# A change to a kernel

A Trainium2 kernel in raw Bass for eight cores. Each change is traced through the code before it is run; then its result is given, and at the end why.

## The inputs

From the reference program:

~~~python
kernel_name = 'mk_sandwich_d1_jaxref_4096_a152df'
def setup_inputs(seed: int = 0):
    np.random.seed(seed)
    _w = jnp.asarray
    def _L0_attn_setup():
        import jax, jax.numpy as jnp
        import numpy as np
        BH = 32
        BW = 32
        key = jax.random.key(seed)
        k1, k2, k3, k4 = jax.random.split(key, 4)
        B, S, K, N = (2, 2048, 4096, 4096)
        data = jax.random.normal(k1, (B, S, K), dtype=jnp.float32)
        weight = jax.random.normal(k2, (N, K), dtype=jnp.float32) * 0.02
        bias = jax.random.normal(k3, (N,), dtype=jnp.float32) * 0.02
        Nb, Kb = (N // BH, K // BW)
        block_on = jax.random.uniform(k4, (Nb, Kb)) < 0.3
        mask = jnp.repeat(jnp.repeat(block_on, BH, axis=0), BW, axis=1).astype(jnp.int32)
        return {'data': data, 'mask': mask, 'weight': weight, 'bias': bias}
    _L0_attn_in = _L0_attn_setup()
    def _L0_ffn_setup():
        import jax, jax.numpy as jnp
        import numpy as np
        NUM_EXPERTS = 4
        HIDDEN = 4096
        RANK = 8
        ALPHA = 8.0
        SCALE = ALPHA / RANK
        key = jax.random.key(seed)
        ks = jax.random.split(key, 6)
        B, T, H, E, R = (4, 4096, HIDDEN, NUM_EXPERTS, RANK)
        x = jax.random.normal(ks[0], (B, T, H), dtype=jnp.float32)
        W_up = jax.random.normal(ks[1], (H, H), dtype=jnp.float32) / np.sqrt(H)
        gate_w = jax.random.normal(ks[2], (E, H), dtype=jnp.float32) / np.sqrt(H)
        expert_bias = jnp.zeros((E,), dtype=jnp.float32)
        lora_A = jax.random.normal(ks[3], (E, R, H), dtype=jnp.float32) / np.sqrt(H)
        lora_B = jax.random.normal(ks[4], (E, H, R), dtype=jnp.float32) * 0.01
        return {'x': x, 'W_up': W_up, 'gate_w': gate_w, 'expert_bias': expert_bias, 'lora_A': lora_A, 'lora_B': lora_B}
    _L0_ffn_in = _L0_ffn_setup()
    _d = {
        "L0_attn_data": _L0_attn_in["data"],
        "L0_attn_mask": _L0_attn_in["mask"],
        "L0_attn_weight": _L0_attn_in["weight"],
        "L0_attn_bias": _L0_attn_in["bias"],
        "L0_ffn_W_up": _L0_ffn_in["W_up"],
        "L0_ffn_gate_w": _L0_ffn_in["gate_w"],
        "L0_ffn_expert_bias": _L0_ffn_in["expert_bias"],
        "L0_ffn_lora_A": _L0_ffn_in["lora_A"],
        "L0_ffn_lora_B": _L0_ffn_in["lora_B"],
    }
    _x0 = _d["L0_attn_data"]
    _d["L0_attn_data"] = jax.random.normal(jax.random.fold_in(jax.random.key(seed), 1), (1, 8192, 4096), dtype=_x0.dtype)
    del _x0
    return _d
~~~

## The kernel

This version passes the check below.

~~~python
import numpy as np
import ml_dtypes
from contextlib import ExitStack
import concourse.bass as bass
import concourse.mybir as mybir
from concourse.bass_utils import run_bass_kernel_spmd
F32 = mybir.dt.float32
BF16 = mybir.dt.bfloat16
I32 = mybir.dt.int32
AF = mybir.ActivationFunctionType
ALU = mybir.AluOpType
AX = mybir.AxisListType
D = 4096
T = 1024
TC = 8
KC = 32
JN = 16
NS = 256
HALF = 2048
NCORES = 8
CK = 8
CW = CK * NS
NCH = JN * KC // CK
RING = 12
HEAD = 6
FIRST = [(0, 0), (1, 0), (0, 1), (1, 1), (2, 0), (2, 1)] + [(j, i) for i in range(2, 5) for j in range(3)] + \
    [(0, 5), (1, 5), (0, 6), (2, 5), (1, 6), (0, 7), (2, 6), (1, 7), (2, 7)]
LAST = [(12, 0), (13, 0), (15, 0), (12, 1), (13, 1), (15, 1), (12, 2), (14, 0), (13, 2), (14, 1), (15, 2), (14, 2)] + \
    [(j, i) for i in range(3, 8) for j in (12, 13, 14, 15)]
XBUF = [0, 1, 2, 0, 3, 1, 4, 0, 5, 1, 2, 3, 4, 0, 5, 1]
XUSE = [XBUF[:n].count(XBUF[n]) for n in range(16)]
ATTN = [(j, i) for j in range(JN) for i in range(TC)]
FFN = FIRST + [(j, i) for j in range(3, 12) for i in range(TC)] + LAST
NB = len(ATTN)
POS = {(3, j, i): s for s, (j, i) in enumerate(ATTN)}
POS.update({(5, j, i): NB + s for s, (j, i) in enumerate(FFN)})
TILE_END = [max(POS[3 if t < JN else 5, t % JN, i] for i in range(TC)) + 1 for t in range(2 * JN)]
TILE_HEAD = [min(POS[3 if t < JN else 5, t % JN, i] for i in range(TC)) for t in range(2 * JN)]
ROW_END = [max(POS[5, j, i] for j in range(JN)) for i in range(TC)]
TR_A = [5, 7, 10, 13, 16, 19, 21, 24]
TR_B = [6, 8, 11, 14, 17, 20, 22, 25]
SQ_A = [0, 0, 0, 9, 12, 15, 18, 21]
SQ_B = [0, 0, 0, 10, 13, 16, 19, 22]
GATE = [7, 9, 12, 15, 18, 21, 23, 26]
def build_program():
    nc = bass.Bass("TRN2", target_bir_lowering=False, dynamic_dma_scratch_size=4096)
    i_x = nc.dram_tensor("x", [T, D], F32, kind="ExternalInput").ap()
    i_mw = nc.dram_tensor("mw", [NCH, 128, CW], I32, kind="ExternalInput").ap()
    i_bw = nc.dram_tensor("bw", [NCH, 128, CW], F32, kind="ExternalInput").ap()
    i_bu = nc.dram_tensor("bu", [NCH, 128, CW], F32, kind="ExternalInput").ap()
    i_ag = nc.dram_tensor("agh", [128, 32 * 36], F32, kind="ExternalInput").ap()
    i_bb = nc.dram_tensor("bb", [32, D], F32, kind="ExternalInput").ap()
    i_bias = nc.dram_tensor("bias", [1, D], F32, kind="ExternalInput").ap()
    i_eb = nc.dram_tensor("ebias", [1, 4], F32, kind="ExternalInput").ap()
    i_id = nc.dram_tensor("ident", [128, 128], BF16, kind="ExternalInput").ap()
    i_g = nc.dram_tensor("gmat", [128, 128], BF16, kind="ExternalInput").ap()
    i_tw = nc.dram_tensor("tiew", [1, 4], F32, kind="ExternalInput").ap()
    d_xmid = nc.dram_tensor("xmid", [T, D], F32, kind="Internal").ap()
    o_y = nc.dram_tensor("y", [T, D], F32, kind="ExternalOutput").ap()
    with ExitStack() as st:
        sb = lambda n, s, d: st.enter_context(nc.sbuf_tensor(n, s, d))
        psum = lambda n, s, d: st.enter_context(nc.psum_tensor(n, s, d))
        sem = lambda n: st.enter_context(nc.semaphore(n))
        fm = sb("fm", [128, KC * 1024], BF16)
        mo = sb("mo", [128, TC * 4096], BF16)
        wr = sb("wr", [128, RING * CW], BF16)
        stage = sb("stage", [128, 4 * CW], F32)
        agb = sb("agb", [128, 32 * 36], BF16)
        zfm = sb("zfm", [128, T], BF16)
        bbj = sb("bbj", [128, 4 * NS], BF16)
        identb = sb("identb", [128, 128], BF16)
        gmatb = sb("gmatb", [128, 128], BF16)
        psj = sb("psj", [128, 4 * 64], BF16)
        bm = sb("bm", [128, 4 * 64], I32)
        acc = sb("acc", [128, 2 * 128], F32)
        junk = sb("junk", [128, NS], BF16)
        bnst = sb("bnst", [128, 8 * 6], F32)
        bnmv = sb("bnmv", [128, 2 * 4], F32)
        rq1 = sb("rq1", [128, 2 * 4], F32)
        st2 = sb("st2", [128, 6 * 8], F32)
        st3 = sb("st3", [128, 8 * 6], F32)
        st4 = sb("st4", [128, 8 * 7], F32)
        hs3 = sb("hs3", [128, 8 * 4], F32)
        lg = sb("lg", [128, 4], F32)
        lgm = sb("lgm", [128, 2], F32)
        ohm = sb("ohm", [128, 8], F32)
        zpb = sb("zpb", [128, 32], BF16)
        ebias_b = sb("ebias_b", [128, 4], F32)
        tiew_b = sb("tiew_b", [128, 4], F32)
        epsv = sb("epsv", [128, 1], F32)
        warm = sb("warm", [128, 1], F32)
        pm = [psum("pm%d" % b, [128, 512], F32) for b in range(4)]
        pt = [psum("pt%d" % b, [128, 1024], BF16) for b in range(2)]
        pk = [psum("pk%d" % b, [128, 512], F32) for b in range(2)]
        d_const = [sem("d_const%d" % n) for n in range(2)]
        d_eb = [sem("d_eb%d" % n) for n in range(2)]
        d_ag = sem("d_ag")
        d_bias = sem("d_bias")
        d_bb = [sem("d_bb%d" % n) for n in range(4)]
        d_x = [sem("d_x%d" % n) for n in range(8)]
        d_mask = [sem("d_mask%d" % n) for n in range(4)]
        d_w = [sem("d_w%d" % n) for n in range(RING)]
        d_wl = sem("d_wl")
        d_xr = [sem("d_xr%d" % n) for n in range(4)]
        d_xm = [sem("d_xm%d" % n) for n in range(4)]
        d_xf = [sem("d_xf%d" % n) for n in range(6)]
        d_y = [sem("d_y%d" % n) for n in range(6)]
        v_k = sem("v_k")
        v_bn = sem("v_bn")
        v_r1 = sem("v_r1")
        v_a1 = sem("v_a1")
        v_seg = sem("v_seg")
        v_bm = sem("v_bm")
        v_wm = sem("v_wm")
        v_ev = sem("v_ev")
        v_s2 = sem("v_s2")
        v_s3 = sem("v_s3")
        v_s4 = sem("v_s4")
        v_res = sem("v_res")
        v_n3 = sem("v_n3")
        v_gate = sem("v_gate")
        v_zt = sem("v_zt")
        v_y = sem("v_y")
        a_sd1 = sem("a_sd1")
        a_n1 = sem("a_n1")
        a_tev = sem("a_tev")
        a_q = sem("a_q")
        a_sd2 = sem("a_sd2")
        a_sd3 = sem("a_sd3")
        a_sd4 = sem("a_sd4")
        a_sq3 = sem("a_sq3")
        a_ev = sem("a_ev")
        a_xc = sem("a_xc")
        t_tr = sem("t_tr")
        t_g = sem("t_g")
        t_mm = sem("t_mm")
        t_z = sem("t_z")
        t_zt = sem("t_zt")
        mof = mo[:, :].bitcast(F32)
        stagei = stage[:, :].bitcast(I32)
        stageb = stage[:, :].bitcast(BF16)
        fmf = fm[:, :].bitcast(F32)
        xin = lambda c: mof[:, (c % 4) * 4096:(c % 4 + 1) * 4096]
        xh1 = lambda c: wr[:, (8 + 2 * (c % 2)) * CW:(10 + 2 * (c % 2)) * CW]
        slot = lambda q: (wr[:, (q % RING) * CW:(q % RING + 1) * CW] if q < 2 * NCH - 4 else
                          stageb[:, (q % 4) * CW:(q % 4 + 1) * CW])
        mslot = lambda q: stagei[:, (q % 4) * CW:(q % 4 + 1) * CW]
        xhalf = lambda i, h: stage[:, (i % 2) * 4096 + h * HALF:(i % 2) * 4096 + (h + 1) * HALF]
        xfin = lambda n: (stage[:, 4096 + XBUF[n] * HALF:4096 + (XBUF[n] + 1) * HALF] if XBUF[n] < 2 else
                          fmf[:, (XBUF[n] - 2) * HALF:(XBUF[n] - 1) * HALF])
        mohalf = lambda i, h: mo[:, i * 4096 + h * HALF:i * 4096 + (h + 1) * HALF]
        moblk = lambda j, i: mo[:, i * 4096 + j * NS:i * 4096 + (j + 1) * NS]
        accs = lambda j, i: acc[:, i * 16 + j:i * 16 + j + 1]
        accq = lambda j, i: acc[:, 128 + i * 16 + j:128 + i * 16 + j + 1]
        acc_v = acc[:, :].rearrange("p (s i j) -> p s i j", s=2, j=16)
        SUM, SQ, VAR, SD, R, C = range(6)
        s2 = lambda f, i, n: st2[:, f * 8 + i:f * 8 + i + n]
        s3 = lambda f, i: st3[:, i * 6 + f:i * 6 + f + 1]
        s4 = lambda f, i: st4[:, i * 7 + f:i * 7 + f + 1]
        LN2_SET = [(0, 1), (1, 1), (2, 1), (3, 5)]
        w_cnt = lambda q: 16 * (q // RING + 1)
        bslot = lambda j: 3 if j == JN - 1 else j % 3
        def sync_prog(e):
            e.dma_start(out=identb[:, :], in_=i_id[:, :]).then_inc(d_const[0], 16)
            def load_x(c):
                for h in range(2):
                    if c >= 4:
                        e.wait_ge(a_n1 if h else v_a1, c - 3)
                    e.dma_start(out=xin(c)[:, h * HALF:(h + 1) * HALF],
                                in_=i_x[c * 128:(c + 1) * 128, h * HALF:(h + 1) * HALF]
                                ).then_inc(d_x[(c % 4) * 2 + h], 16)
            def load_mask(q):
                if q >= 4:
                    e.wait_ge(v_seg, q - 3)
                e.dma_start(out=mslot(q), in_=i_mw[q, :, :]).then_inc(d_mask[q % 4], 16)
            for c in range(4):
                load_x(c)
            e.dma_start(out=gmatb[:, :], in_=i_g[:, :]).then_inc(d_const[1], 16)
            for c in range(4, TC):
                load_mask(c - 4)
                load_x(c)
            for q in range(4, NCH):
                load_mask(q)
            for i in range(TC):
                for h in range(2):
                    s = (i % 2) * 2 + h
                    if i < 2:
                        e.wait_ge(v_seg, NCH - 3 + s)
                    else:
                        e.wait_ge(v_n3, 2 * (i - 2) + h + 1)
                        e.wait_ge(a_sq3, 2 * (i - 2) + h + 1)
                        e.wait_ge(d_xm[s], 16 * (i // 2))
                    e.dma_start(out=xhalf(i, h),
                                in_=i_x[i * 128:(i + 1) * 128, h * HALF:(h + 1) * HALF]).then_inc(d_xr[s], 16)
            for n in range(16):
                i, h = n // 2, n % 2
                e.wait_ge(v_y, n + 1)
                e.dma_start(out=o_y[i * 128:(i + 1) * 128, h * HALF:(h + 1) * HALF],
                            in_=xfin(n)).then_inc(d_y[XBUF[n]], 16)
            for b in range(6):
                e.wait_ge(d_y[b], 16 * XBUF.count(b))
            for s in range(4):
                e.wait_ge(d_xm[s], 16 * 4)
        def gpsimd_prog(e):
            def load_w(t, c):
                q = 4 * t + c
                src = i_bw if t < JN else i_bu
                if t == 2 * JN - 1:
                    if c == 0:
                        e.wait_ge(d_xm[0], 16 * 4)
                        e.wait_ge(d_xm[1], 16 * 4)
                        e.wait_ge(v_n3, 14)
                        e.wait_ge(a_sq3, 14)
                    e.dma_start(out=slot(q), in_=src[q % NCH, :, :]).then_inc(d_wl, 16)
                    return
                if t >= 3:
                    e.wait_ge(t_mm, TILE_END[t - 3])
                e.dma_start(out=slot(q), in_=src[q % NCH, :, :]).then_inc(d_w[q % RING], 16)
            def load_xmid(n):
                i, h = n // 2, n % 2
                b = XBUF[n]
                if XUSE[n] > 0:
                    e.wait_ge(d_y[b], 16 * XUSE[n])
                elif b < 2:
                    e.wait_ge(v_n3, 16)
                    e.wait_ge(a_sq3, 16)
                    e.wait_ge(d_xm[2 + b], 16 * 4)
                else:
                    e.wait_ge(t_mm, ROW_END[b - 2] + 1)
                    e.wait_ge(t_z, b - 1)
                e.wait_ge(d_xm[(i % 2) * 2 + h], 16 * (i // 2 + 1))
                e.dma_start(out=xfin(n), in_=d_xmid[i * 128:(i + 1) * 128, h * HALF:(h + 1) * HALF]
                            ).then_inc(d_xf[b], 16)
            def load_bb(j):
                if 3 <= j < JN - 1:
                    e.wait_ge(t_mm, TILE_END[JN + j - 3])
                b = bslot(j)
                e.dma_start(out=bbj[0:32, b * NS:(b + 1) * NS],
                            in_=i_bb[:, j * NS:(j + 1) * NS]).then_inc(d_bb[b], 16)
            for c in range(4):
                e.wait_ge(d_x[((c + 2) % 4) * 2 + 1], 16 * ((c + 2) // 4 + 1))
                load_w(0, c)
            e.wait_ge(d_x[5], 32)
            for c in range(2):
                load_w(1, c)
            e.wait_ge(v_a1, TC)
            e.wait_ge(a_n1, TC)
            e.dma_start(out=mo[:, 7 * 4096:8 * 4096],
                        in_=i_bias[0:1, :].broadcast_to([128, D])).then_inc(d_bias, 16)
            for c in range(2, 4):
                load_w(1, c)
            e.wait_ge(t_tr, 4 * TC)
            for c in range(4):
                load_w(2, c)
            e.dma_start(out=agb[:, :], in_=i_ag[:, :]).then_inc(d_ag, 16)
            e.wait_ge(v_k, 4)
            for j in range(3):
                load_bb(j)
            for t in list(range(3, 2 * JN - 3)) + [2 * JN - 1, 2 * JN - 3, 2 * JN - 2]:
                if t == 2 * JN - 3:
                    load_xmid(0)
                    load_xmid(1)
                for c in range(4):
                    load_w(t, c)
                if t - JN >= 3:
                    load_bb(t - JN)
            for n in range(2, 16):
                load_xmid(n)
        def tensor_prog(e):
            def transposes(n, src, groups):
                for g in groups:
                    seq = 4 * n + g
                    if seq >= 2:
                        e.wait_ge(a_tev, seq - 1)
                    for u in range(8):
                        kc = g * 8 + u
                        ins = e.transpose(pt[g % 2][:, u * 128:(u + 1) * 128],
                                          src[:, kc * 128:(kc + 1) * 128], identb[:, :])
                    ins.then_inc(t_tr, 1)
            def mask_groups(q):
                e.wait_ge(v_seg, q + 1)
                if q >= 2:
                    e.wait_ge(v_bm, q - 1)
                e.matmul(pk[q % 2][:, 0:64], gmatb[:, :], psj[:, (q % 4) * 64:(q % 4 + 1) * 64],
                         start=True, stop=True).then_inc(t_g, 1)
            def acc_chunk(bank, t, i, c, stop):
                for u in range(CK):
                    k = c * CK + u
                    ins = e.matmul(bank[:, 0:NS], fm[:, i * 4096 + k * 128:i * 4096 + (k + 1) * 128],
                                   slot(4 * t + c)[:, u * NS:(u + 1) * NS],
                                   start=(k == 0), stop=(stop and k == KC - 1))
                return ins
            def bank_free(s):
                if s >= 4:
                    if s - 4 < NB:
                        e.wait_ge(v_ev, s - 3)
                    else:
                        e.wait_ge(a_ev, 2 * (s - 4 - NB) + 2)
            def attn_block(j, i):
                s = POS[3, j, i]
                bank_free(s)
                for c in range(4):
                    if s == TILE_HEAD[j]:
                        e.wait_ge(v_wm, 4 * j + c + 1)
                    ins = acc_chunk(pm[s % 4], j, i, c, True)
                ins.then_inc(t_mm, 1)
            def head_chunk(j, c, group, at):
                e.wait_ge(v_wm, 4 * j + c + 1)
                for i in range(4):
                    if c == 0:
                        bank_free(POS[3, j, i])
                    if i == at:
                        mask_groups(group)
                    ins = acc_chunk(pm[i], j, i, c, True)
                    if c == 3:
                        ins.then_inc(t_mm, 1)
            def gates(i):
                e.wait_ge(a_tev, 32 + 4 * i + 4)
                if i >= 2:
                    e.wait_ge(v_zt, i - 1)
                for k in range(KC):
                    ins = e.matmul(pk[i % 2][:, 0:36], fm[:, i * 4096 + k * 128:i * 4096 + (k + 1) * 128],
                                   agb[:, k * 36:(k + 1) * 36], start=(k == 0), stop=(k == KC - 1))
                ins.then_inc(t_z, 1)
            def z_transpose(i):
                e.wait_ge(v_gate, 6 * i + 6)
                e.transpose(pk[i % 2][:, :].bitcast(BF16)[0:32, 512:640], zpb[:, :], identb[:, :]).then_inc(t_zt, 1)
            def ffn_block(j, i):
                s = POS[5, j, i]
                t = JN + j
                bank_free(s)
                for c in range(4):
                    if s == TILE_HEAD[t]:
                        if j == JN - 1:
                            e.wait_ge(d_wl, 16 * 4)
                        else:
                            e.wait_ge(d_w[(4 * t + c) % RING], w_cnt(4 * t + c))
                    acc_chunk(pm[s % 4], t, i, c, False)
                    if j == 0 and c == 1:
                        z_transpose(i)
                if j == 0:
                    e.wait_ge(v_zt, i + 1)
                if s == TILE_HEAD[t]:
                    e.wait_ge(d_bb[bslot(j)], 16 if j == JN - 1 else 16 * (j // 3 + 1))
                e.matmul(pm[s % 4][:, 0:NS], zfm[:, i * 128:(i + 1) * 128],
                         bbj[:, bslot(j) * NS:(bslot(j) + 1) * NS], start=False, stop=True).then_inc(t_mm, 1)
            def transposes1(c):
                e.wait_ge(v_a1, c + 1)
                transposes(c, xh1(c), (0, 1))
                e.wait_ge(a_n1, c + 1)
                transposes(c, xh1(c), (2, 3))
            e.wait_ge(d_const[0], 16)
            for c in range(4):
                transposes1(c)
            e.wait_ge(d_const[1], 16)
            e.wait_ge(a_tev, 16)
            for c in range(4):
                mask_groups(c)
                transposes1(4 + c)
                head_chunk(0, c, -1, -1)
            e.wait_ge(a_tev, 4 * TC)
            for j in range(JN):
                if 1 <= j < HEAD:
                    head_chunk(j, 0, -1, -1)
                    head_chunk(j, 1, 4 * j + 2, 0)
                    head_chunk(j, 2, 4 * j + 3, 2)
                    head_chunk(j, 3, -1, -1)
                for i in range(4 if j < HEAD else 0, TC):
                    attn_block(j, i)
                    if j < HEAD and i in (5, 6):
                        mask_groups(4 * (j + 1) + i - 5)
                    if j == HEAD - 1 and i == 7:
                        mask_groups(4 * HEAD + 2)
                        mask_groups(4 * HEAD + 3)
                    if j >= HEAD and i % 2 == 0 and j + 1 < JN:
                        mask_groups(4 * (j + 1) + i // 2)
                    if j == JN - 1:
                        for r in range(TC):
                            mid_tensor(e, r, i, transposes, gates)
            for n, (j, i) in enumerate(FFN):
                ffn_block(j, i)
                for r in range(TC):
                    mid_tensor(e, r, 8 + n, transposes, gates)
        def mid_tensor(e, r, p, transposes, gates):
            if p == TR_A[r]:
                e.wait_ge(v_n3, 2 * r + 1)
                transposes(TC + r, mo[:, r * 4096:(r + 1) * 4096], (0, 1))
            if p == TR_B[r]:
                e.wait_ge(v_n3, 2 * r + 2)
                transposes(TC + r, mo[:, r * 4096:(r + 1) * 4096], (2, 3))
            if p == GATE[r]:
                if r == 0:
                    e.wait_ge(d_ag, 16)
                    e.wait_ge(v_bm, NCH)
                gates(r)
        def vector_prog(e):
            def ln1_stats(c):
                for h in range(2):
                    e.wait_ge(d_x[(c % 4) * 2 + h], 16 * (c // 4 + 1))
                    for u in range(4):
                        n = 4 * h + u
                        e.bn_stats(bnst[:, 6 * n:6 * n + 6], xin(c)[:, n * 512:(n + 1) * 512]).then_inc(v_bn, 1)
                b = c % 4
                e.wait_ge(v_bn, 9 * c + 8)
                e.bn_aggr(bnmv[:, 2 * b:2 * b + 2], bnst[:, :]).then_inc(v_bn, 1)
            def ln1_apply(c):
                b = c % 4
                e.wait_ge(a_sd1, c + 1)
                e.reciprocal(rq1[:, 2 * b:2 * b + 1], bnmv[:, 2 * b + 1:2 * b + 2]).then_inc(v_r1, 1)
                e.wait_ge(v_r1, 2 * c + 1)
                e.scalar_tensor_tensor(rq1[:, 2 * b + 1:2 * b + 2], in0=bnmv[:, 2 * b:2 * b + 1], scalar=-1.0,
                                       in1=rq1[:, 2 * b:2 * b + 1], op0=ALU.mult, op1=ALU.mult).then_inc(v_r1, 1)
                if c >= 2:
                    e.wait_ge(t_tr, 4 * (c - 1))
                e.tensor_scalar(out=xh1(c)[:, 0:HALF], in0=xin(c)[:, 0:HALF], scalar1=bnmv[:, 2 * b:2 * b + 1],
                                scalar2=rq1[:, 2 * b:2 * b + 1], op0=ALU.subtract,
                                op1=ALU.mult).then_inc(v_a1, 1)
            def mask_sum(q):
                e.wait_ge(d_mask[q % 4], 16 * (q // 4 + 1))
                if q >= 4:
                    e.wait_ge(t_g, q - 3)
                with nc.allow_low_precision(reason="a block sum of mask ints is compared with zero"):
                    e.tensor_reduce(out=psj[:, (q % 4) * 64:(q % 4 + 1) * 64],
                                    in_=mslot(q).rearrange("p (g w) -> p g w", w=32),
                                    axis=AX.X, op=ALU.add).then_inc(v_seg, 1)
            def mask_apply(q):
                b = bm[:, (q % 4) * 64:(q % 4 + 1) * 64]
                e.wait_ge(t_g, q + 1)
                if q >= 4:
                    e.wait_ge(v_wm, q - 3)
                e.tensor_scalar(out=b, in0=pk[q % 2][:, 0:64], scalar1=0.0, scalar2=-1.0, op0=ALU.is_gt,
                                op1=ALU.mult).then_inc(v_bm, 1)
                e.wait_ge(d_w[q % RING], w_cnt(q))
                e.wait_ge(v_bm, q + 1)
                ap = slot(q).bitcast(I32).rearrange("p (g w) -> p g w", w=16)
                e.tensor_tensor(out=ap, in0=ap, in1=b.unsqueeze(2).broadcast_to([128, 64, 16]),
                                op=ALU.bitwise_and).then_inc(v_wm, 1)
            def evict(j, i):
                s = POS[3, j, i]
                e.wait_ge(t_mm, s + 1)
                e.scalar_tensor_tensor(out=moblk(j, i), in0=pm[s % 4][:, 0:NS], scalar=1.0,
                                       in1=moblk(j, 7),
                                       op0=ALU.mult, op1=ALU.add, accum_out=accs(j, i)).then_inc(v_ev, 1)
            def ln2(g):
                i, n = LN2_SET[g]
                e.wait_ge(v_ev, POS[3, JN - 1, i + n - 1] + 1)
                e.wait_ge(a_q, POS[3, JN - 1, i + n - 1] + 1)
                e.reduce_sum(st2[:, 0:16].rearrange("p (f i) -> p f i", i=8)[:, :, i:i + n],
                             acc_v[:, :, i:i + n, :], axis=AX.X).then_inc(v_s2, 1)
                e.wait_ge(v_s2, 4 * g + 1)
                e.tensor_mul(s2(VAR, i, n), s2(SUM, i, n), s2(SUM, i, n)).then_inc(v_s2, 1)
                e.wait_ge(v_s2, 4 * g + 2)
                e.scalar_tensor_tensor(s2(VAR, i, n), in0=s2(SQ, i, n), scalar=float(D), in1=s2(VAR, i, n),
                                       op0=ALU.mult, op1=ALU.subtract).then_inc(v_s2, 1)
            def ln2_r(g):
                i, n = LN2_SET[g]
                e.wait_ge(a_sd2, g + 1)
                e.reciprocal(s2(R, i, n), s2(SD, i, n)).then_inc(v_s2, 1)
            def residual(i, h):
                n = (i % 2) * 2 + h
                e.wait_ge(d_xr[n], 16 * (i // 2 + 1))
                e.wait_ge(v_s2, 4 * min(i, 3) + 4)
                e.scalar_tensor_tensor(out=xhalf(i, h), in0=mohalf(i, h), scalar=s2(R, i, 1),
                                       in1=xhalf(i, h), op0=ALU.mult, op1=ALU.add,
                                       accum_out=hs3[:, 4 * i + h:4 * i + h + 1]).then_inc(v_res, 1)
            def ln3(i):
                e.wait_ge(v_res, 2 * i + 2)
                e.wait_ge(a_sq3, 2 * i + 2)
                e.reduce_sum(st3[:, i * 6:i * 6 + 2], hs3[:, 4 * i:4 * i + 4].rearrange("p (f h) -> p f h", h=2),
                             axis=AX.X).then_inc(v_s3, 1)
                e.wait_ge(v_s3, 5 * i + 1)
                e.tensor_mul(s3(VAR, i), s3(SUM, i), s3(SUM, i)).then_inc(v_s3, 1)
                e.wait_ge(v_s3, 5 * i + 2)
                e.scalar_tensor_tensor(s3(VAR, i), in0=s3(SQ, i), scalar=float(D), in1=s3(VAR, i),
                                       op0=ALU.mult, op1=ALU.subtract).then_inc(v_s3, 1)
                e.tensor_scalar(s3(C, i), s3(SUM, i), 1.0 / D, None, ALU.mult).then_inc(v_s3, 1)
            def ln3_r(i):
                e.wait_ge(a_sd3, i + 1)
                e.reciprocal(s3(R, i), s3(SD, i)).then_inc(v_s3, 1)
            def apply3(i):
                e.wait_ge(v_s3, 5 * i + 5)
                for h in range(2):
                    e.tensor_scalar(out=mohalf(i, h), in0=xhalf(i, h), scalar1=s3(C, i),
                                    scalar2=s3(R, i), op0=ALU.subtract,
                                    op1=ALU.mult).then_inc(v_n3, 1)
            def gate(i):
                b = 6 * i
                z = pk[i % 2]
                e.wait_ge(t_z, i + 1)
                e.tensor_add(lg[:, :], z[:, 32:36], ebias_b[:, :]).then_inc(v_gate, 1)
                e.wait_ge(v_gate, b + 1)
                e.reduce_max(lgm[:, 0:1], lg[:, :], axis=AX.X).then_inc(v_gate, 1)
                e.wait_ge(v_gate, b + 2)
                e.scalar_tensor_tensor(ohm[:, 0:4], in0=lg[:, :], scalar=lgm[:, 0:1], in1=tiew_b[:, :],
                                       op0=ALU.is_ge, op1=ALU.mult).then_inc(v_gate, 1)
                e.wait_ge(v_gate, b + 3)
                e.reduce_max(lgm[:, 1:2], ohm[:, 0:4], axis=AX.X).then_inc(v_gate, 1)
                e.wait_ge(v_gate, b + 4)
                e.tensor_scalar(ohm[:, 4:8], ohm[:, 0:4], lgm[:, 1:2], None, ALU.is_equal).then_inc(v_gate, 1)
                e.wait_ge(v_gate, b + 5)
                if i >= 1:
                    e.wait_ge(t_zt, i)
                e.tensor_tensor(out=zpb[:, :].rearrange("p (x r) -> p x r", r=8),
                                in0=z[:, 0:32].rearrange("p (x r) -> p x r", r=8),
                                in1=ohm[:, 4:8].unsqueeze(2).broadcast_to([128, 4, 8]),
                                op=ALU.mult).then_inc(v_gate, 1)
            def z_copy(i):
                e.wait_ge(t_zt, i + 1)
                e.tensor_copy(out=zfm[0:32, i * 128:(i + 1) * 128],
                              in_=pk[i % 2][:, :].bitcast(BF16)[0:32, 512:640]).then_inc(v_zt, 1)
            def c2_all():
                e.wait_ge(v_s2, 16)
                e.scalar_tensor_tensor(s2(C, 0, 8), in0=s2(SUM, 0, 8), scalar=-1.0 / D, in1=s2(R, 0, 8),
                                       op0=ALU.mult, op1=ALU.mult).then_inc(v_s2, 1)
            def ln4(i):
                b = 6 * i
                e.wait_ge(a_ev, 2 * (ROW_END[i] - NB) + 2)
                e.reduce_sum(st4[:, i * 7:i * 7 + 2], acc_v[:, :, i, :], axis=AX.X).then_inc(v_s4, 1)
                e.wait_ge(v_s4, b + 1)
                e.tensor_mul(s4(VAR, i), s4(SUM, i), s4(SUM, i)).then_inc(v_s4, 1)
                e.wait_ge(v_s4, b + 2)
                e.scalar_tensor_tensor(s4(VAR, i), in0=s4(SQ, i), scalar=float(D), in1=s4(VAR, i),
                                       op0=ALU.mult, op1=ALU.subtract).then_inc(v_s4, 1)
                e.wait_ge(a_sd4, i + 1)
                e.reciprocal(s4(R, i), s4(SD, i)).then_inc(v_s4, 1)
                e.wait_ge(v_s4, b + 4)
                e.scalar_tensor_tensor(s4(C, i), in0=s4(SUM, i), scalar=-1.0 / D, in1=s4(R, i),
                                       op0=ALU.mult, op1=ALU.mult).then_inc(v_s4, 1)
                e.wait_ge(v_s4, b + 5)
                e.wait_ge(v_s2, 17)
                e.tensor_add(s4(C + 1, i), s4(C, i), s2(C, i, 1)).then_inc(v_s4, 1)
            def final(i):
                for h in range(2):
                    e.wait_ge(a_xc, 2 * i + h + 1)
                    e.scalar_tensor_tensor(out=xfin(2 * i + h), in0=mohalf(i, h), scalar=s4(R, i),
                                           in1=xfin(2 * i + h), op0=ALU.mult, op1=ALU.add).then_inc(v_y, 1)
            e.memset(epsv[:, :], 1e-5).then_inc(v_k, 1)
            e.memset(zfm[:, :], 0.0).then_inc(v_k, 1)
            e.memset(bbj[:, :], 0.0).then_inc(v_k, 1)
            e.memset(psj[:, :], 0.0).then_inc(v_k, 1)
            e.wait_ge(v_k, 4)
            for c in range(4):
                ln1_stats(c)
                ln1_apply(c)
            mask_sum(0)
            for c in range(4):
                ln1_stats(4 + c)
                if c >= 1:
                    mask_sum(c)
                ln1_apply(4 + c)
                mask_apply(c)
            e.wait_ge(d_bias, 16)
            for j in range(HEAD):
                q = 4 * j
                if j >= 1:
                    mask_sum(q + 2)
                    mask_apply(q + 2)
                    mask_sum(q + 3)
                    mask_apply(q + 3)
                for i in range(4):
                    evict(j, i)
                mask_sum(q + 4)
                evict(j, 4)
                mask_sum(q + 5)
                evict(j, 5)
                mask_apply(q + 4)
                evict(j, 6)
                mask_apply(q + 5)
                evict(j, 7)
            q = 4 * HEAD
            mask_sum(q + 2)
            mask_sum(q + 3)
            mask_apply(q + 2)
            mask_apply(q + 3)
            mask_sum(q + 4)
            for j in range(HEAD, JN - 1):
                for i in range(TC):
                    evict(j, i)
                    q = 4 * (j + 1) + (i + 1) // 2
                    if i % 2 == 0:
                        mask_apply(q)
                    elif q < NCH:
                        mask_sum(q)
            J = JN - 1
            e.wait_ge(d_eb[0], 16)
            e.wait_ge(d_eb[1], 16)
            evict(J, 0)
            ln2(0)
            ln2_r(0)
            residual(0, 0)
            evict(J, 1)
            residual(0, 1)
            evict(J, 2)
            ln2(1)
            ln2_r(1)
            ln3(0)
            ln3_r(0)
            apply3(0)
            residual(1, 0)
            ln2(2)
            evict(J, 3)
            residual(1, 1)
            ln2_r(2)
            evict(J, 4)
            ln3(1)
            ln3_r(1)
            evict(J, 5)
            apply3(1)
            evict(J, 6)
            evict(J, 7)
            gate(0)
            ln2(3)
            residual(2, 0)
            ln2_r(3)
            z_copy(0)
            residual(2, 1)
            ln3(2)
            gate(1)
            ln3_r(2)
            z_copy(1)
            apply3(2)
            residual(3, 0)
            residual(3, 1)
            ln3(3)
            ln3_r(3)
            apply3(3)
            for i in range(4, TC + 2):
                if i < TC:
                    residual(i, 0)
                    residual(i, 1)
                gate(i - 2)
                z_copy(i - 2)
                if i < TC:
                    ln3(i)
                    ln3_r(i)
                    apply3(i)
            c2_all()
            for i in range(TC):
                ln4(i)
                final(i)
        def scalar_prog(e):
            def sqrt(sm, cnt, dst, src, done):
                e.wait_ge(sm, cnt)
                e.activation(dst, src, AF.Sqrt, bias=epsv[:, 0:1], scale=1.0 / (D * D)).then_inc(done, 1)
            def tev(n, i, groups):
                for g in groups:
                    e.wait_ge(t_tr, 4 * n + g + 1)
                    e.copy(out=fm[:, i * 4096 + g * 1024:i * 4096 + (g + 1) * 1024], in_=pt[g % 2][:, :]).then_inc(a_tev, 1)
            def square(j, i):
                s = POS[3, j, i]
                e.wait_ge(v_ev, s + 1)
                if s >= 1:
                    e.wait_ge(a_q, s)
                e.activation(junk[:, :], moblk(j, i), AF.Square, accum_out=accq(j, i)).then_inc(a_q, 1)
            def sqrt2(g):
                i, n = LN2_SET[g]
                sqrt(v_s2, 4 * g + 3, s2(SD, i, n), s2(VAR, i, n), a_sd2)
            def sqrt3(i):
                sqrt(v_s3, 5 * i + 3, s3(SD, i), s3(VAR, i), a_sd3)
            def sq3(i, h):
                n = (i % 2) * 2 + h
                e.wait_ge(v_res, 2 * i + h + 1)
                e.dma_start(out=d_xmid[i * 128:(i + 1) * 128, h * HALF:(h + 1) * HALF],
                            in_=xhalf(i, h)).then_inc(d_xm[n], 16)
                e.activation(mohalf(i, h), xhalf(i, h), AF.Square,
                             accum_out=hs3[:, 4 * i + 2 + h:4 * i + 3 + h]).then_inc(a_sq3, 1)
            def ffn_evict(n):
                j, i = FFN[n]
                s = NB + n
                e.wait_ge(t_mm, s + 1)
                e.activation(out=moblk(j, i), in_=pm[s % 4][:, 0:NS], func=AF.Identity,
                             accum_out=accs(j, i)).then_inc(a_ev, 1)
                if n == 0:
                    e.wait_ge(a_q, NB)
                else:
                    e.wait_ge(a_ev, 2 * n)
                e.activation(out=junk[:, :], in_=pm[s % 4][:, 0:NS], func=AF.Square,
                             accum_out=accq(j, i)).then_inc(a_ev, 1)
            def close(i):
                sqrt(v_s4, 6 * i + 3, s4(SD, i), s4(VAR, i), a_sd4)
                e.wait_ge(v_s4, 6 * i + 6)
                for h in range(2):
                    e.wait_ge(d_xf[XBUF[2 * i + h]], 16 * (XUSE[2 * i + h] + 1))
                    e.activation(xfin(2 * i + h), xfin(2 * i + h), AF.Identity, bias=s4(C + 1, i), scale=1.0).then_inc(a_xc, 1)
            e.dma_start(out=ebias_b[:, :], in_=i_eb.broadcast_to([128, 4])).then_inc(d_eb[0], 16)
            e.dma_start(out=tiew_b[:, :], in_=i_tw.broadcast_to([128, 4])).then_inc(d_eb[1], 16)
            e.wait_ge(v_k, 1)
            e.activation(warm[:, :], epsv[:, 0:1], AF.Sqrt)
            for c in range(TC):
                b = c % 4
                e.wait_ge(v_bn, 9 * c + 9)
                e.activation(bnmv[:, 2 * b + 1:2 * b + 2], bnmv[:, 2 * b + 1:2 * b + 2], AF.Sqrt,
                             bias=epsv[:, 0:1], scale=1.0).then_inc(a_sd1, 1)
                e.wait_ge(v_r1, 2 * c + 2)
                if c >= 2:
                    e.wait_ge(t_tr, 4 * (c - 1))
                e.activation(xh1(c)[:, HALF:D], xin(c)[:, HALF:D], AF.Identity, bias=rq1[:, 2 * b + 1:2 * b + 2],
                             scale=rq1[:, 2 * b:2 * b + 1]).then_inc(a_n1, 1)
                tev(c, c, range(4))
            for j in range(JN - 1):
                for i in range(TC):
                    square(j, i)
            J = JN - 1
            square(J, 0)
            sqrt2(0)
            sq3(0, 0)
            square(J, 1)
            sq3(0, 1)
            square(J, 2)
            sqrt2(1)
            sqrt3(0)
            sq3(1, 0)
            sqrt2(2)
            square(J, 3)
            tev(TC, 0, (0, 1))
            sq3(1, 1)
            square(J, 4)
            sqrt3(1)
            tev(TC, 0, (2, 3))
            square(J, 5)
            square(J, 6)
            square(J, 7)
            sqrt2(3)
            tev(TC + 1, 1, (0, 1))
            sq3(2, 0)
            for n in range(len(FFN)):
                p = 8 + n
                ffn_evict(n)
                for i in range(1, TC):
                    if i >= 2 and p == TR_A[i]:
                        tev(TC + i, i, (0, 1))
                    if p == TR_B[i]:
                        tev(TC + i, i, (2, 3))
                if p == 8:
                    sq3(2, 1)
                    sqrt3(2)
                for i in range(3, TC):
                    if p == SQ_A[i]:
                        sq3(i, 0)
                    if p == SQ_B[i]:
                        sq3(i, 1)
                        sqrt3(i)
                for i in range(TC):
                    if NB + n == ROW_END[i]:
                        close(i)
        with nc.Block() as blk:
            blk.sync(sync_prog)
            blk.tensor(tensor_prog)
            blk.vector(vector_prog)
            blk.scalar(scalar_prog)
            blk.gpsimd(gpsimd_prog)
    return nc
def _host_layout(inputs):
    x = np.asarray(inputs["L0_attn_data"], np.float32).reshape(8192, D)
    mask = np.ascontiguousarray(np.asarray(inputs["L0_attn_mask"], np.int32).T)
    WT = np.ascontiguousarray(np.asarray(inputs["L0_attn_weight"], np.float32).T)
    WU = np.ascontiguousarray(np.asarray(inputs["L0_ffn_W_up"], np.float32).T)
    def chunks(a):
        return np.ascontiguousarray(
            a.reshape(KC // CK, CK, 128, JN, NS).transpose(3, 0, 2, 1, 4).reshape(NCH, 128, CW))
    mw = chunks(mask)
    bw = chunks(WT)
    bu = chunks(WU)
    lA = np.asarray(inputs["L0_ffn_lora_A"], np.float32).reshape(32, D)
    gw = np.asarray(inputs["L0_ffn_gate_w"], np.float32)
    AG = np.concatenate([lA, gw], axis=0)
    agh = np.ascontiguousarray(
        AG.T.reshape(KC, 128, 36).transpose(1, 0, 2).reshape(128, KC * 36))
    bb = np.ascontiguousarray(
        np.asarray(inputs["L0_ffn_lora_B"], np.float32).transpose(0, 2, 1).reshape(32, D))
    bias = np.asarray(inputs["L0_attn_bias"], np.float32).reshape(1, D)
    ebias = np.asarray(inputs["L0_ffn_expert_bias"], np.float32).reshape(1, 4)
    ident = np.eye(128, dtype=ml_dtypes.bfloat16)
    gmat = np.zeros((128, 128), dtype=ml_dtypes.bfloat16)
    for g in range(4):
        gmat[g * 32:(g + 1) * 32, g * 32:(g + 1) * 32] = 1
    tiew = np.array([[4.0, 3.0, 2.0, 1.0]], dtype=np.float32)
    shared = dict(mw=mw, bw=bw, bu=bu, agh=agh, bb=bb, bias=bias, ebias=ebias,
                  ident=ident, gmat=gmat, tiew=tiew)
    in_maps = []
    for c in range(NCORES):
        m = dict(shared)
        m["x"] = np.ascontiguousarray(x[c * T:(c + 1) * T])
        in_maps.append(m)
    return in_maps
def kernel(**inputs):
    in_maps = _host_layout(inputs)
    nc = build_program()
    res = run_bass_kernel_spmd(nc, in_maps, core_ids=list(range(NCORES)))
    out = np.concatenate([np.asarray(r["y"], np.float32) for r in res.results], axis=0)
    return np.ascontiguousarray(out.reshape(1, 8192, D))
~~~

## The check

Each version is built for the chip and then run in the instruction-level simulator with its race detector on. The run must end, and the outputs must be finite and agree with the reference within bounds. A version can fail by a data race, a semaphore race, a deadlock, NaN or inf, wrong values, a read of memory that it has not written, or a refusal by the build. The simulator fills memory that was never written with NaN and refuses most reads of bytes that still belong to an earlier tile. The race detector takes semaphore waits and drains, with what follows from them, as order. Queue order serves between TensorE's matmuls and transposes, except in the row-tile case below; on another engine it does not order a compute instruction's write after an earlier compute instruction's read, whatever the distance. It also counts as data races, when nothing orders them, two engines on one PSUM bank and 32-partition quadrant, reads included; two matmuls from different row tiles of one tiling mode into one bank and quadrant; and two Pool instructions in which different Q7 cores both read or both write the same 16 partitions, the cores being counted from each operand's start partition. A wait on an engine's compute instruction covers its earlier compute instructions. Most reads of SBUF or PSUM bytes last written under another tensor's name are refused, padding included.

## Change 1, to the kernel above

~~~diff
--- before.py
+++ after.py
@@ -65,6 +65,7 @@
         mo = sb("mo", [128, TC * 4096], BF16)
         wr = sb("wr", [128, RING * CW], BF16)
         stage = sb("stage", [128, 4 * CW], F32)
+        onesb = sb("onesb", [128, 128], BF16)
         agb = sb("agb", [128, 32 * 36], BF16)
         zfm = sb("zfm", [128, T], BF16)
         bbj = sb("bbj", [128, 4 * NS], BF16)
@@ -105,6 +106,9 @@
         d_xm = [sem("d_xm%d" % n) for n in range(4)]
         d_xf = [sem("d_xf%d" % n) for n in range(6)]
         d_y = [sem("d_y%d" % n) for n in range(6)]
+        t_bias = sem("t_bias")
+        a_bias = sem("a_bias")
+        v_bias = sem("v_bias")
         v_k = sem("v_k")
         v_bn = sem("v_bn")
         v_r1 = sem("v_r1")
@@ -142,6 +146,8 @@
         fmf = fm[:, :].bitcast(F32)
         xin = lambda c: mof[:, (c % 4) * 4096:(c % 4 + 1) * 4096]
         xh1 = lambda c: wr[:, (8 + 2 * (c % 2)) * CW:(10 + 2 * (c % 2)) * CW]
+        brow = wr[:, 4 * CW:6 * CW]
+        bwide = wr[:, 6 * CW:8 * CW]
         slot = lambda q: (wr[:, (q % RING) * CW:(q % RING + 1) * CW] if q < 2 * NCH - 4 else
                           stageb[:, (q % 4) * CW:(q % 4 + 1) * CW])
         mslot = lambda q: stagei[:, (q % 4) * CW:(q % 4 + 1) * CW]
@@ -237,16 +243,15 @@
                 b = bslot(j)
                 e.dma_start(out=bbj[0:32, b * NS:(b + 1) * NS],
                             in_=i_bb[:, j * NS:(j + 1) * NS]).then_inc(d_bb[b], 16)
+            e.dma_start(out=brow[0:1, :], in_=i_bias[0:1, :]).then_inc(d_bias, 16)
             for c in range(4):
                 e.wait_ge(d_x[((c + 2) % 4) * 2 + 1], 16 * ((c + 2) // 4 + 1))
                 load_w(0, c)
-            e.wait_ge(d_x[5], 32)
+            e.wait_ge(t_bias, 8)
+            e.wait_ge(d_x[7], 32)
             for c in range(2):
                 load_w(1, c)
-            e.wait_ge(v_a1, TC)
-            e.wait_ge(a_n1, TC)
-            e.dma_start(out=mo[:, 7 * 4096:8 * 4096],
-                        in_=i_bias[0:1, :].broadcast_to([128, D])).then_inc(d_bias, 16)
+            e.wait_ge(v_bias, 1)
             for c in range(2, 4):
                 load_w(1, c)
             e.wait_ge(t_tr, 4 * TC)
@@ -349,6 +354,13 @@
                 transposes(c, xh1(c), (0, 1))
                 e.wait_ge(a_n1, c + 1)
                 transposes(c, xh1(c), (2, 3))
+            e.wait_ge(v_k, 5)
+            e.wait_ge(d_bias, 16)
+            for b in range(8):
+                if b >= 4:
+                    e.wait_ge(a_bias, b - 3)
+                e.matmul(pm[b % 4][:, :], onesb[0:1, :], brow[0:1, b * 512:(b + 1) * 512],
+                         start=True, stop=True).then_inc(t_bias, 1)
             e.wait_ge(d_const[0], 16)
             for c in range(4):
                 transposes1(c)
@@ -357,9 +369,12 @@
             for c in range(4):
                 mask_groups(c)
                 transposes1(4 + c)
+                if c == 0:
+                    e.wait_ge(a_bias, 8)
                 head_chunk(0, c, -1, -1)
             e.wait_ge(a_tev, 4 * TC)
             for j in range(JN):
+                q = 4 * (j + 1)
                 if 1 <= j < HEAD:
                     head_chunk(j, 0, -1, -1)
                     head_chunk(j, 1, 4 * j + 2, 0)
@@ -367,13 +382,14 @@
                     head_chunk(j, 3, -1, -1)
                 for i in range(4 if j < HEAD else 0, TC):
                     attn_block(j, i)
-                    if j < HEAD and i in (5, 6):
-                        mask_groups(4 * (j + 1) + i - 5)
-                    if j == HEAD - 1 and i == 7:
-                        mask_groups(4 * HEAD + 2)
-                        mask_groups(4 * HEAD + 3)
-                    if j >= HEAD and i % 2 == 0 and j + 1 < JN:
-                        mask_groups(4 * (j + 1) + i // 2)
+                    if j < HEAD - 1 and i in (5, 6):
+                        mask_groups(q + i - 5)
+                    if j == HEAD - 1:
+                        mask_groups(q + i - 4)
+                    if j == HEAD and i == 0:
+                        mask_groups(q)
+                    if j >= HEAD and i % 2 == 0 and q + 1 + i // 2 < NCH:
+                        mask_groups(q + 1 + i // 2)
                     if j == JN - 1:
                         for r in range(TC):
                             mid_tensor(e, r, i, transposes, gates)
@@ -538,7 +554,8 @@
             e.memset(zfm[:, :], 0.0).then_inc(v_k, 1)
             e.memset(bbj[:, :], 0.0).then_inc(v_k, 1)
             e.memset(psj[:, :], 0.0).then_inc(v_k, 1)
-            e.wait_ge(v_k, 4)
+            e.memset(onesb[:, :], 1.0).then_inc(v_k, 1)
+            e.wait_ge(v_k, 5)
             for c in range(4):
                 ln1_stats(c)
                 ln1_apply(c)
@@ -549,8 +566,10 @@
                     mask_sum(c)
                 ln1_apply(4 + c)
                 mask_apply(c)
-            e.wait_ge(d_bias, 16)
-            for j in range(HEAD):
+            e.wait_ge(a_n1, TC)
+            e.tensor_copy(out=mo[:, 7 * 4096:8 * 4096], in_=bwide).then_inc(v_bias, 1)
+            e.wait_ge(v_bias, 1)
+            for j in range(HEAD - 1):
                 q = 4 * j
                 if j >= 1:
                     mask_sum(q + 2)
@@ -568,19 +587,26 @@
                 mask_apply(q + 5)
                 evict(j, 7)
             q = 4 * HEAD
-            mask_sum(q + 2)
-            mask_sum(q + 3)
-            mask_apply(q + 2)
-            mask_apply(q + 3)
-            mask_sum(q + 4)
+            mask_sum(q - 2)
+            mask_apply(q - 2)
+            mask_sum(q - 1)
+            mask_apply(q - 1)
+            for i in range(4):
+                evict(HEAD - 1, i)
+            mask_sum(q)
+            for i in range(4):
+                evict(HEAD - 1, 4 + i)
+                mask_sum(q + i + 1)
+                mask_apply(q + i)
+            mask_sum(q + 5)
             for j in range(HEAD, JN - 1):
+                q = 4 * (j + 1)
                 for i in range(TC):
                     evict(j, i)
-                    q = 4 * (j + 1) + (i + 1) // 2
                     if i % 2 == 0:
-                        mask_apply(q)
-                    elif q < NCH:
-                        mask_sum(q)
+                        mask_apply(q + i // 2)
+                    elif q + 2 + i // 2 < NCH:
+                        mask_sum(q + 2 + i // 2)
             J = JN - 1
             e.wait_ge(d_eb[0], 16)
             e.wait_ge(d_eb[1], 16)
@@ -686,6 +712,9 @@
             e.dma_start(out=tiew_b[:, :], in_=i_tw.broadcast_to([128, 4])).then_inc(d_eb[1], 16)
             e.wait_ge(v_k, 1)
             e.activation(warm[:, :], epsv[:, 0:1], AF.Sqrt)
+            for b in range(8):
+                e.wait_ge(t_bias, b + 1)
+                e.copy(out=bwide[:, b * 512:(b + 1) * 512], in_=pm[b % 4][:, :]).then_inc(a_bias, 1)
             for c in range(TC):
                 b = c % 4
                 e.wait_ge(v_bn, 9 * c + 9)
~~~

### Trace

**Step 1. Hunks.**
- New SBUF tensor `onesb` [128,128] BF16; new semaphores `t_bias`, `a_bias`, `v_bias`.
- `brow` aliases `wr` slots 4–5, `bwide` slots 6–7.
- Pool: the bias DMA moves first, to `brow[0:1]` with `d_bias`; `d_x[5]` becomes `d_x[7]`; the waits on `v_a1`, `a_n1` and the broadcast into `mo` go; waits on `t_bias`, `v_bias` come.
- TensorE: eight K=1 matmuls into `pm[0..3]`; `a_bias >= 8` before the first head chunk; mask groups run further ahead from j=5.
- VectorE: a fifth memset, a copy of `bwide` into `mo` row 7, a new sum/apply schedule from j=5.
- ScalarE: eight PSUM copies into `bwide` before LN1.

**Step 2. Space.** In bytes per partition: `fm` 65536, `mo` 65536, `wr` 49152, `stage` 32768 make 212992. The rest: 2304+2048+2048+256+256+512+1024+1024+512 = 9984, and the small tiles from `bnst` to `warm` 1152. The sum is 224128, with `onesb` 224384. The 229376 of the partition less the 4096 set by `dynamic_dma_scratch_size` is 225280, leaving 896. Rounding the few tiles below 32 bytes adds under 200. It fits. Semaphores go from 86 to 89, under the 256 on the core, of which some are reserved.

**Step 3. The bias DMA and matmuls.** `brow` is 2·2048 = 4096 columns, matching `i_bias` [1,4096]. The DMA casts float32 to bf16 and is issued from Pool, where the Trainium skill's DMA page puts casts. The matmul reads `onesb[0:1, :]` (1×128) and `brow[0:1, b*512:(b+1)*512]` (1×512), giving [128,512] fp32, exactly one bank. Only partition 0 of `brow` is read, and it is written; `d_bias >= 16` covers it. `onesb` is the fifth memset and `v_k >= 5` covers it. One product with 1.0 reproduces the bf16 bias exactly, so values equal those of the earlier cast.

Could banks collide? For b=4, `pm[0]` is rewritten after `a_bias >= 1`, the copy of b=0; for b=7, after `a_bias >= 4`. ScalarE reads `pm[b % 4]` after `t_bias >= b+1`. Transposes use `pt`, mask groups `pk`. The first attention write to `pm[0..3]` follows `e.wait_ge(a_bias, 8)`. That also keeps the K=1 tiles and the K=128 matmuls apart in each bank.

**Step 4. Ring slots.** `load_w(0, 0..3)` writes slots 0–3; `xh1` uses 8–11. `load_w(1, 0..1)` overwrites `brow` after `t_bias >= 8`, when all readers have ended. `load_w(1, 2..3)` overwrites `bwide` after `v_bias >= 1`, when its only reader has ended. Closed by those two waits.

**Step 5. A cycle at the start?** Pool issues the bias DMA with no wait, so `d_bias` arrives; the memsets need nothing; the eight matmuls and copies alternate; ScalarE then starts LN1. `load_w(0,2)` wants `d_x[1] >= 32`, that is x tile 4, which waits for `v_a1` and `a_n1` at 1. `d_x[7] >= 32` wants tile 7, needing both at 4. Tiles 0–3 need no weights, so these come. `v_bias` comes after `mask_apply(3)`, which needs slot 3, loaded before. `mask_apply(4)` needs slot 4, loaded before the `v_bias` wait. No cycle.

**Step 6. The copy into `mo` row 7.** `mo` columns 28672–32767 are the upper half of `xin(7)`. Its readers are ScalarE's activation, covered by `a_n1 >= 8`, and VectorE's own `bn_stats`, covered by `e.wait_ge(v_bn, 9 * c + 8)` in `ln1_stats(7)`. The reading of `bwide` depends on ScalarE copies issued before that activation; a wait on an engine's compute instruction covers its earlier compute instructions. Evictions then read row 7 after `v_bias >= 1`.

The dropped chain through `v_a1 >= TC` also ordered `ln1_apply(7)`'s read of row 6 before `evict(0,6)`. Is that still ordered? `evict` waits for `t_mm`, whose first increment follows `transposes1(7)`, which waits for `v_a1 >= 8`. Yes, through TensorE.

**Step 7. The mask order by hand.** VectorE sums in order: through j=4 up to 21, then 22, 23, 24, 25–28 in the j=5 loop, 29; j=6 gives 30–33; j=14 (q=60) gives 62, 63, and stops because 64 is not below `NCH`. Applies: 20, 21, 22, 23, 24–27, then four a tile, 60–63 last. TensorE: groups 20, 21 at j=4; 22, 23 in the head of j=5; 24–27 after blocks 4–7; at j=6, 28 and 29 after block 0, then 30, 31, 32; j=7 gives 33–36; j=14 gives 61–63. All 64 appear once, in order, on each side.

**Step 8. Can they block each other?** Group 24 follows block (5,4) and wants `v_seg >= 25`: sum 24 follows `evict(5,3)`, whose block is done. VectorE then runs `evict(5,4)`, sum 25 (`t_g >= 22`), apply 24 (`t_g >= 25`). Group 27 wants `v_seg >= 28` (sum 27, after `evict(5,6)`) and `v_bm >= 26` (apply 25): both precede anything needing group 27.

Block (6,0) wants `v_wm` 25–28, applies 24–27; apply 27 wants group 27, issued before it. Group 29 wants sum 29, which follows apply 27 and needs `t_g >= 26`, and `v_bm >= 28`. Then group 30, after (6,2), wants sum 30 (after `evict(6,1)`) and apply 28 (after `evict(6,0)`). Group 32 wants sum 32 after `evict(6,5)` and apply 30. Block (7,0) wants apply 31, after `evict(6,6)`. At j=14 apply 63 follows `evict(14,6)` and group 63 was issued after (14,4). No cycle.

**Step 9. Reuse under the longer lead.** `psj` and `mslot` hold four: sum 29 waits `t_g >= 26`, so group 25 has read its slot; load_mask(33) waits `v_seg >= 30`. `pk` holds two: group 29 writes `pk[1]` only after apply 27 read it. `bm`: apply 28 waits `v_wm >= 25`. Weights: apply 28 needs tile 7's load, gated by `TILE_END[4]`, long past.

**Step 10. In-place row 7 in the reordered j=5.** `evict(5,6)` reads `moblk(5,7)`, which `evict(5,7)` writes. Between them stands apply 26 with `e.wait_ge(v_bm, q + 1)` on a later VectorE instruction, which covers the earlier read. The j≥6 loop keeps an apply after block 6 likewise. The last tile's order is untouched. `gates(0)` still waits `v_bm >= 64`.

**Step 11. Weighing.** No fault was found. The riskiest access is the VectorE copy into `mo` row 7 over x tile 7, closed by `e.wait_ge(a_n1, TC)`; the next is the two-ahead mask pipeline at j=5/6, closed by `e.wait_ge(v_bm, q - 1)` and `e.wait_ge(t_g, q - 3)`. The forecast is a pass, with leftover risk in the tight SBUF space and the one-row matmul.

Verdict before the run: it passes the check (chance of passing: 88 in 100).

### Result

The version passed the check.

## Why change 1 passed

A near version deadlocked:

~~~text
DeadlockException: Deadlock detected!
simulate(): machine quiescent with 5 timeline(s) still parked — deadlock:
  Core 0: DVE is stuck at I-11073 (EventSemaphore, just before kernel.py:445): t_g (Sem185) is 63 and must be >= 64. Everything found on this core that adds to it has run; PE I-4720 (Matmult, kernel.py:289) is the last in program order.
  Core 0: PL is stuck at I-12903 (EventSemaphore, just before kernel.py:224): t_mm (Sem186) is 120 and must be >= 128. PE I-4856 (Matmult, kernel.py:294) would add 1, but comes 8 instructions after I-4848, where PE is stuck; 135 more instructions would add to it.
[cut]
~~~

From that version to this one:

~~~diff
--- before.py
+++ after.py
@@ -387,4 +387,6 @@
                     if j == HEAD - 1:
                         mask_groups(q + i - 4)
+                    if j == HEAD and i == 0:
+                        mask_groups(q)
                     if j >= HEAD and i % 2 == 0 and q + 1 + i // 2 < NCH:
                         mask_groups(q + 1 + i // 2)
~~~

The version holds because the changed mask schedule still issues every group exactly once. `mask_groups` has its lead raised: 24–27 follow blocks 4–7 of j=5, and from j=6 the loop issues `q + 1 + i // 2`, which at q=28 begins with 29. Group 28 lies between the two ranges. Only `if j == HEAD and i == 0:` with `mask_groups(q)` issues it.

VectorE's applies run 0–63, and apply q waits for `t_g` at q + 1. With group 28 present, 64 groups are issued in the same order, the last being 63 after block (14,4).

The near version lacks exactly those two lines. Its TensorE issues 63 groups, so each later apply is served by the next group's increment until none remains. The message shows this: `t_g` "is 63 and must be >= 64", the wait of apply 63, with every adder already run. Apply 63 would give `v_wm` 64, which the head block of tile 15 needs. PE is therefore likely parked on that wait at I-4848, leaving `t_mm` at 120 = 15 × 8, and Pool waits for `TILE_END[15]` = 128.

The deciding rule comes from the code and the message: a wait on a count can be met only if enough increments are issued.

The trace in hindsight. The forecast was right. Steps 7 and 8 decided it: step 7 lists group 28 and then 29 after block 0 of j=6 and finds all 64 groups, and step 8 follows the counts across the switch to the longer lead. The space sum (224384 of 225280), the 89 semaphores and the waits for sums 25 and 29 and groups 27, 29, 30 and 32 all agree with the code.

Step 10 rested the last tile on "order is untouched". There `evict(J, 6)` and `evict(J, 7)` are adjacent, with no printed wait covering the first one's read of row 7. The pass shows only that the checker did not report it. The result also settles the doubts left in step 11, the tight space and the one-row matmul, for the check; a chip was not run.

To carry over. When a software pipeline's lead is lengthened partway through a loop, list the indices issued on each engine across the switch and confirm that each appears once and that the total reaches the last waited count.
